# A change to a kernel

A Trainium2 kernel in raw Bass. Each change is traced through the code before it is run; then its result is given, and at the end why.

## The inputs

The reference program's inputs, by name, type and shape:

~~~text
L0_attn_hidden_states: float32 [1, 4096, 256]
L0_attn_Wq: float32 [256, 256]
L0_attn_bq: float32 [256]
L0_attn_Wk: float32 [256, 256]
L0_attn_bk: float32 [256]
L0_attn_Wv: float32 [256, 256]
L0_attn_bv: float32 [256]
L0_attn_Wo: float32 [256, 256]
L0_attn_bo: float32 [256]
L0_attn_rel_W: float32 [3, 512]
L0_attn_rel_b: float32 [3]
L0_attn_logical_bias: float32 [16, 3]
L0_attn_gate_W: float32 [16, 256]
L0_attn_gate_b: float32 [16]
L0_ffn_Wg: float32 [256, 8]
L0_ffn_W1: float32 [8, 256, 1024]
L0_ffn_b1: float32 [8, 1024]
L0_ffn_W2: float32 [8, 1024, 256]
L0_ffn_b2: float32 [8, 256]
~~~

## The kernel

This version passes the check below. Parts that the changes do not touch are left out, as marked.

~~~python
from contextlib import ExitStack
import concourse.bass as bass
from concourse import mybir
F32 = mybir.dt.float32
F16 = mybir.dt.float16
U32 = mybir.dt.uint32
I32 = mybir.dt.int32
ALU = mybir.AluOpType
ACT = mybir.ActivationFunctionType
AX = mybir.AxisListType
P = 128
S, D, H, HD = 4096, 256, 16, 16
NT = S // P
# ... lines 14 to 16 left out
NB, BI = 8, 8
IS = P // 2
PARTS = 4
JU = 512
UNITS = S // JU
# ... lines 22 to 25 left out
E, F, TOP = 8, 1024, 2
FT = F // P
TB = 512
# ... lines 29 to 38 stand in the diff
PAIRN = PAIRS * MXU
MX_RING = 3
AHEAD = 16
# ... lines 42 to 66 left out
def identity_into(nc, pool, t, zeroed, made):
    nc.gpsimd.memset(t, 0.0).then_inc(zeroed, 1)
    pool.wait_ge(zeroed, 1)
    nc.gpsimd.affine_select(out=t, in_=t, compare_op=ALU.not_equal, fill=1.0, base=0,
                            pattern=[[-1, P]], channel_multiplier=1).then_inc(made, 1)
def project_inputs(nc, kst, vp, hidden, wqT, bq, wkT, bk, wvT, bv, relT, rel_b, lbT, gwT, gate_b,
                   q_dram, c_dram, const_dram, dj_dram):
    with ExitStack() as ctx:
        def sb(name, shape, dt=F32):
            return ctx.enter_context(nc.sbuf_tensor("a_" + name, shape, dt))
        def sem(name):
            return ctx.enter_context(nc.semaphore("a_" + name))
        ps = ctx.enter_context(nc.psum_tensor("a_ps", [P, 8, 512], F32))
# ... lines 80 to 107 left out
        x_in = [sem(f"x_in{q}") for q in range(4)]
        w_in, zeroed, ident_made, ones_made = (sem(n) for n in ("w_in", "zeroed", "ident_made", "ones_made"))
        dve_step, q_scaled = sem("dve_step"), sem("q_scaled")
        var_done, std_done, xn_done, wts_done = (sem(n) for n in ("var_done", "std_done", "xn_done", "wts_done"))
        pe_job, act_job, dve_job, hi_done = sem("pe_job"), sem("act_job"), sem("dve_job"), sem("hi_done")
        dj_out = [sem("dj_out0"), sem("dj_out1")]
        ez_done, consts_done, c_done = sem("ez_done"), sem("consts_done"), sem("c_done")
        stored = sem("stored")
        k_filled = {2: sem("k_filled2"), 3: sem("k_filled3")}
# ... lines 117 to 135 left out
        def _(sp):
            for q in range(4):
                sp.dma_start(x[:, 8 * q:8 * q + 8, :],
                             hidden.rearrange("o (t p) d -> (o p) t d", p=P)[:, 8 * q:8 * q + 8, :]).then_inc(x_in[q], 16)
# ... lines 140 to 274 left out
        def _(act):
# ... lines 276 to 293 left out
            def job(n):
# ... lines 295 to 307 left out
                if kind == "T":
                    nc.scalar.copy(xnT[:, j % 2, (j // 2) * 512:(j // 2) * 512 + 512], ps[:, n % 8, :]).then_inc(act_job, 1)
                if kind == "DJ":
                    if j >= 2:
                        act.wait_ge(dj_out[j % 2], 16 * (j // 2))
                    nc.scalar.copy(dj32[:, j % 2, :], ps[0:4, n % 8, :]).then_inc(act_job, 1)
# ... lines 314 to 328 left out
            for n in range(done, len(kinds)):
                if kinds[n] == ("DJ", 0):
                    act.wait_ge(dve_job, dve_before(n))
                    nc.scalar.activation(gate[:, :, :], g[:, :, 0:H], ACT.Exp, scale=-1.0).then_inc(ez_done, 1)
                job(n)
        @block.tensor
        def _(pe):
            pe.wait_ge(ident_made, 1)
            for n, (kind, j) in enumerate(kinds):
# ... lines 338 to 340 left out
                if kind == "T":
                    c, tb = j % 2, j // 2
                    pe.wait_ge(xn_done, 4 * tb + 4)
# ... lines 344 to 376 left out
def attend(nc, kst, vp, dj_dram, q_dram, c_dram, const_dram, m_dram, att_dram, xs_dram):
    with ExitStack() as ctx:
        def sb(name, shape, dt=F32):
            return ctx.enter_context(nc.sbuf_tensor("b_" + name, shape, dt))
        def sem(name):
            return ctx.enter_context(nc.semaphore("b_" + name))
# ... lines 383 to 397 left out
        rhi = sb("rhi", [P, 4, JU], F16)
        rlo = sb("rlo", [P, 4, JU], F16)
        mxp = sb("mxp", [P, H, MXU])
        mrow = sb("mrow", [P, H])
        m16 = sb("m16", [P, H], F16)
# ... lines 403 to 409 stand in the diff
                 "d_ready", "e_ready", "sum_ready", "ln_ready", "r_ready", "hi_ready", "lo_ready",
                 "r_in0", "r_in1",
                 "acc_read", "o_turned", "att_step", "att_made", "att_out", "sp_waited", "pool_waited", "zeros_made", "zero_out")
        s = {n: sem(n) for n in names}
# ... lines 414 to 421 left out
        def sp_dj(sp, u):
            sp.dma_start(dj[:, u].rearrange("p n j -> p (n j)"),
                         dj_dram[u].rearrange("(k n) j -> k (n j)", k=2).unsqueeze(1).broadcast_to([2, IS, 2 * JU])).then_inc(s[f"dj_in{min(u // 2, 1)}"], 16)
        def sp_consts(sp, x, par):
# ... lines 426 to 434 left out
            sp.dma_start(bound[:, par],
                         const_dram[bass.ds(x, 1)].rearrange("o p n -> (o p) n")[:, 4:4 + H]).then_inc(s[f"const_in{par}"], 16)
# ... lines 437 to 453 left out
        def sp_m_in(sp, x, par):
            sp.wait_ge(s["m_out"], 16 * x + 16)
            waited(sp)
            for side in range(2):
# ... lines 458 to 466 stand in the diff
            sp.wait_ge(s["cval_zeroed"], 1)
            for x in range(2):
                sp_consts(sp, x, x)
            for u in range(2):
                sp_dj(sp, u)
            sp_q(sp, 1, 1, 1)
# ... lines 473 to 479 stand in the diff
                sp_r(sp, 0, 0, side, range(3))
            sp_m_out(sp, 0)
            sp_m_in(sp, 0, 0)
            def chunk(c, par, nth, last, slot4):
                more = not last and not (isinstance(c, int) and c + 2 >= NT)
                for u in range(UNITS):
                    for step, (side, parts) in enumerate(((0, (0, 1)), (0, (2,)), (1, (0,)), (1, (1, 2)))):
# ... lines 487 to 489 left out
                        if u + 1 < UNITS:
# ... lines 491 to 494 left out
                            sp_m_out(sp, c + 1)
                        if u == M_UNIT and step == 2 and not last:
# ... lines 497 to 504 stand in the diff
                        sp_consts(sp, c + 2, par)
# ... lines 506 to 512 stand in the diff
                pool.wait_ge(s["m_in"], 32 * (x + 1))
                if not (isinstance(x, int) and x < 2):
                    pool.wait_ge(s["scores_ready"], STEPS * (x - 1))
            nc.gpsimd.tensor_tensor(cm[:, par, half],
                                    cval[:, par, :, half:H:2].unsqueeze(3).broadcast_to([P, NB, PAIRS, BI]),
                                    eye[:, :].unsqueeze(1).unsqueeze(1).broadcast_to([P, NB, PAIRS, BI]),
                                    ALU.mult).then_inc(s["c_made"], 1)
        def pool_sum(pool, x, g):
            n = 16 * x + g
            pool.wait_ge(s["e_ready"], n + 1)
            nc.gpsimd.tensor_tensor(ex[:, g % 2, 0], ex[:, g % 2, 0], ex[:, g % 2, 1], ALU.add).then_inc(s["sum_ready"], 1)
        def pool_parts(pool, x, g):
            u, n = g // 2, 16 * x + g
            pool.wait_ge(s["r_ready"], n + 1)
            if not (isinstance(x, int) and x == 0 and u < 2):
                pool.wait_ge(s[f"r_in{u % 2}"], 96 * (UNITS // 2 * x + u // 2))
# ... lines 529 to 532 left out
            nc.gpsimd.tensor_tensor(rlo[:, slot], ex[:, g % 2, 0], rhi[:, slot], ALU.subtract).then_inc(s["lo_ready"], 1)
        @block.gpsimd
        def _(pool):
# ... lines 536 to 542 stand in the diff
                pool.wait_ge(s["eye_made"], n + 1)
                nc.gpsimd.affine_select(out=eye[:, :], in_=eye[:, :], compare_op=ALU.not_equal, fill=1.0,
                                        base=-row, pattern=[[-PARTS, BI]], channel_multiplier=1).then_inc(s["eye_made"], 1)
# ... lines 546 to 565 left out
        def act_r_exp(act, x, n):
# ... lines 567 to 570 left out
            nc.scalar.activation(ex[:, k].rearrange("p n j -> p (n j)"), dl[:, k].rearrange("p n j -> p (n j)"),
                                 ACT.Exp).then_inc(s["e_ready"], 1)
        def act_r_inv(act, x, n):
# ... lines 574 to 577 left out
            nc.scalar.activation(ex[:, k, 0], ex[:, k, 0], ACT.Exp, scale=-1.0).then_inc(s["r_ready"], 1)
        @block.scalar
        def _(act):
# ... lines 581 to 584 left out
            def chunk(c, par, nth, last, slot4):
                for jt in range(NT):
                    for half in range(2):
                        act.wait_ge(s["scores_ready"], STEPS * c + 2 * jt + half + 1)
                        nc.scalar.activation(pr[:, jt % 2, half, :], sc[:, half].rearrange("p a b -> p (a b)"),
                                             ACT.Exp).then_inc(s["p_ready"], 1)
# ... lines 591 to 596 left out
        def dve_d(dve, x, par, nth, g, n):
            u, side = g // 2, g % 2
            if g == 0 and n == 0:
                dve.wait_ge(s[f"const_in{par}"], 80 * nth)
# ... lines 601 to 610 left out
        def dve_m(dve, x, par, nth):
            dve.wait_ge(s["mx_used"], 2 * PAIRN * (x + 1))
            nc.vector.tensor_reduce(mrow[:, :], mxp[:, :, :], AX.X, ALU.max).then_inc(s["m_step"], 1)
# ... lines 614 to 616 left out
            nc.vector.scalar_tensor_tensor(out=m16[:, :], in0=mrow[:, :], scalar=-1.0, in1=bound[:, par],
                                           op0=ALU.mult, op1=ALU.subtract).then_inc(s["m_neg"], 1)
# ... lines 619 to 622 left out
        def dve_out(dve, c):
            dve.wait_ge(s["o_turned"], c + 1)
            t = mx[:, OUT_BANK, :].rearrange("p (g w) -> p g w", w=32)
            nc.vector.reciprocal(rl[:, :], t[:, :, HD]).then_inc(s["att_step"], 1)
            dve.wait_ge(s["att_step"], c + 1)
            dve.wait_ge(s["att_out"], 16 * c + 16)
            nc.vector.tensor_tensor(att[:, :, :], t[:, :, 0:HD], rl[:, :].unsqueeze(2).broadcast_to([P, H, HD]),
                                    ALU.mult).then_inc(s["att_made"], 1)
# ... lines 631 to 670 left out
        def pe_relation(pe, c, par, jt, half):
# ... lines 672 to 674 left out
            if jt % 4 == 0 and half == 0:
                pe.wait_ge(s[f"r_in{u % 2}"], 96 * (UNITS // 2 * c + u // 2 + 1))
# ... lines 677 to 701 left out
        def pe_pair(pe, x, par, nth, slot4, n, bank):
            pair, j0 = n // MXU, n % MXU * 512
            if n == 0:
                pe.wait_ge(s[f"q_in{par}"], 32 * nth)
# ... lines 706 to 737 left out
        def _(pe):
# ... lines 739 to 746 left out
            def chunk(c, par, nth, last, slot4):
                more = not last and not (isinstance(c, int) and c + 2 >= NT)
                for jt in range(NT):
# ... lines 750 to 753 left out
                    pe_step_pair(pe, c, par, nth, slot4, jt, 0, last, more)
                    pe_pv(pe, c, jt)
                    pe_step_pair(pe, c, par, nth, slot4, jt, 1, last, more)
                    if jt == OUT_AT:
# ... lines 758 to 764 stand in the diff
        def sem(name):
# ... lines 766 to 777 stand in the diff
        ident = sb("ident", [P, P])
        earlier = sb("earlier", [P, P])
# ... lines 780 to 784 left out
        lg = sb("lg", [P, NT, E])
        top = sb("top", [P, NT, 8])
        topi = sb("topi", [P, NT, 8], U32)
# ... lines 788 to 796 stand in the diff
        here = sb("here", [P, E])
        base = sb("base", [P, E])
        steps8 = sb("steps8", [P, 8])
        cmp = sb("cmp", [P, E, 8])
        below = sb("below", [P, E, E])
        nblk = sb("nblk", [P, E])
        first_blk = sb("first_blk", [P, E])
        slot = sb("slot", [P, NT, E])
        slot_r = sb("slot_r", [P, TOP, NT, E])
        pos_f = sb("pos_f", [P, TOP, NT])
        pos = sb("pos", [P, TOP, NT], U32)
        blk_cmp = sb("blk_cmp", [1, NBLK, E])
        blk_f = sb("blk_f", [1, NBLK])
        blk_s = sb("blk_s", [1, NBLK, E])
# ... lines 811 to 843 stand in the diff
            return sp.value_load(blk_r[0:1, b:b + 1], min_val=0, max_val=ROOMS - 1)
# ... lines 845 to 850 stand in the diff
        def fetch_first(sp, b):
            par = b % 2
            e = sp.value_load(blk_e[0:1, b:b + 1], min_val=0, max_val=E - 1)
            if b >= 1:
                sp.wait_ge(s["w1_lo"], b)
            if b >= 4:
                sp.wait_ge(s["relu_done"], FT * (b - 3))
            sp.dma_start(w1r[:, :].rearrange("p (c f) -> p c f", c=KC),
                         w1[bass.ds(e, 1)].rearrange("o (c p) f -> p (o c) f", p=P)).then_inc(s[f"w1_in{par}"], 16)
            sp.dma_start(b1b[:, b % 4], b1[bass.ds(e, 1)].rearrange("o (p f) -> (o p) f", f=FT)).then_inc(s[f"w1_in{par}"], 16)
        def fetch_second(sp, b):
            par = b % 2
            e = sp.value_load(blk_e[0:1, b:b + 1], min_val=0, max_val=E - 1)
            if b >= 1:
                sp.wait_ge(s["w2_lo"], b)
            if b >= 4:
# ... lines 867 to 876 stand in the diff
                             (wgs[:, :, :], wg.rearrange("(c p) n -> p c n", p=P)),
                             (bob[:, :], bo.partition_broadcast(P))):
                sp.dma_start(dst, src).then_inc(s["w_in"], 16)
            for q in range(4):
# ... lines 881 to 914 stand in the diff
            pool.wait_ge(s["ones_made"], 2)
            nc.gpsimd.affine_select(out=earlier[:, :], in_=ones[:, :], compare_op=ALU.is_gt, fill=0.0, base=0,
                                    pattern=[[1, P]], channel_multiplier=-1).then_inc(s["tri_made"], 1)
            pool.wait_ge(s["w_in"], 16 * N_W)
            for t in range(0, NT, 4):
                if t % 8 == 0:
                    pool.wait_ge(s[f"h_in{t // 8}"], 16)
                nc.gpsimd.tensor_tensor(x1[:, t:t + 4, :], x1[:, t:t + 4, :],
                                        bob[:, :].unsqueeze(1).broadcast_to([P, 4, D]), ALU.add).then_inc(s["bias_added"], 1)
            for t in range(NT):
# ... lines 925 to 950 stand in the diff
                t = GT * g + 2 * j
                dve.wait_ge(s["projected"], 2 * g + j + 1)
                nc.vector.tensor_tensor(x1[:, t:t + 2, :], x1[:, t:t + 2, :], ps[:, 2 + j, :].rearrange("p (t d) -> p t d", t=2),
                                        ALU.add).then_inc(s["x1_added"], 1)
        def variances(dve, g, links):
            tiles = range(GT * g, GT * g + GT)
            for j in range(2):
                dve.wait_ge(s["x1_added"], 2 * g + j + 1)
                for t in tiles[2 * j:2 * j + 2]:
                    links(nc.vector.bn_stats(stats[:, t], x1[:, t]), t == tiles[-1])
            for t in tiles:
                links(nc.vector.bn_aggr(mv[:, t], stats[:, t]), t == tiles[-1])
            nc.vector.tensor_scalar(rstd[:, GT * g:GT * g + GT], mv[:, GT * g:GT * g + GT, 1], EPS, None,
                                    ALU.add).then_inc(s["var_done"], 1)
        def normalise(dve, g, links):
            dve.wait_ge(s["std_done"], g + 1)
            links(nc.vector.reciprocal(rstd[:, GT * g:GT * g + GT], std[:, GT * g:GT * g + GT]), True)
            for t in range(GT * g, GT * g + GT):
# ... lines 969 to 975 stand in the diff
            nc.vector.tensor_tensor(below[:, :, :], iota_f[:, 0:E].unsqueeze(2).broadcast_to([P, E, E]),
                                    iota_f[:, 0:E].unsqueeze(1).broadcast_to([P, E, E]), ALU.is_gt).then_inc(s["base_made"], 1)
            dve.wait_ge(s["base_made"], 3)
        def choose(dve, g, links):
            tiles = slice(GT * g, GT * g + GT)
            dve.wait_ge(s["gated"], g + 1)
            nc.vector.tensor_copy(lg[:, tiles, :], ps[:, 6, 0:GT * E].rearrange("p (t e) -> p t e", e=E)).then_inc(s["lg_read"], 1)
            dve.wait_ge(s["lg_read"], g + 1)
            for t in range(GT * g, GT * g + GT):
                nc.vector.max(out=top[:, t], in_=lg[:, t]).then_inc(s["top_done"], 1)
# ... lines 986 to 992 stand in the diff
            for r in range(TOP):
                links(nc.vector.tensor_tensor(chosen[:, r, tiles], experts_b, topf[:, tiles, r:r + 1].broadcast_to([P, GT, E]),
                                              ALU.is_equal), r == TOP - 1)
            links(nc.vector.tensor_tensor(mask[:, tiles, :], chosen[:, 0, tiles], chosen[:, 1, tiles], ALU.add), True)
            if g == 0:
                dve.wait_ge(s["ones_made"], 2)
            nc.vector.tensor_reduce(here[:, :], mask[:, tiles, :].rearrange("p t e -> p e t"), AX.X, ALU.add).then_inc(s["mask_made"], 1)
            dve.wait_ge(s["mask_made"], 2 * g + 1)
            nc.vector.tensor_tensor(seen[:, g + 1], seen[:, g], here[:, :], ALU.add).then_inc(s["mask_made"], 1)
            dve.wait_ge(s["mask_made"], 2 * g + 2)
        def place(dve, g, links):
            tiles = slice(GT * g, GT * g + GT)
            dve.wait_ge(s["ranked"], g + 1)
            nc.vector.tensor_tensor(slot[:, tiles, :], ps[:, 7, 0:GT * E].rearrange("p (t e) -> p t e", e=E),
                                    base[:, :].unsqueeze(1).broadcast_to([P, GT, E]), ALU.add).then_inc(s["rank_read"], 1)
            dve.wait_ge(s["rank_read"], g + 1)
# ... lines 1009 to 1012 left out
            nc.vector.tensor_copy(pos[:, :, tiles], pos_f[:, :, tiles]).then_inc(s["pos_made"], 1)
        def blocks(dve, links):
            dve.wait_ge(s["totals_done"], 1)
# ... lines 1016 to 1024 left out
            links(nc.vector.tensor_reduce(blk_f[:, :], blk_cmp[:, :, :], AX.X, ALU.add), False)
            links(nc.vector.tensor_tensor(blk_s[:, :, :], blk_cmp[:, :, :], first, ALU.mult), True)
            links(nc.vector.tensor_reduce(blk_i[:, :], blk_s[:, :, :], AX.X, ALU.max), False)
            links(nc.vector.tensor_scalar(blk_f[:, :], blk_f[:, :], -1.0, None, ALU.add), True)
            nc.vector.tensor_copy(blk_e[:, :], blk_f[:, :]).then_inc(s["blk_made"], 1)
            links(nc.vector.tensor_tensor(blk_i[:, :], iota_f[0:1, :], blk_i[:, :], ALU.subtract), True)
# ... lines 1031 to 1053 stand in the diff
                                        ALU.subtract).then_inc(s["x_lo"], 1)
        def split_h(dve, b, f):
            n = b * FT + f
            dve.wait_ge(s["relu_done"], n + 1)
            nc.vector.tensor_copy(hT[:, b % 2, 0, f], h32[:, n % 2]).then_inc(s["h_split"], 1)
            dve.wait_ge(s["h_split"], 2 * n + 1)
            nc.vector.tensor_tensor(hT[:, b % 2, 1, f], h32[:, n % 2], hT[:, b % 2, 0, f],
                                    ALU.subtract).then_inc(s["h_split"], 1)
        def add_bias(dve, b, t):
            par, nth = b % 2, b // 2
# ... lines 1064 to 1073 stand in the diff
            def links(ins, wait):
                chain[0] += 1
                ins.then_inc(s["dve_step"], 1)
                if wait:
                    dve.wait_ge(s["dve_step"], chain[0])
            constants(dve, links)
            for step in range(GROUPS + 2):
                if step < GROUPS:
                    add_projection(dve, step)
                    variances(dve, step, links)
                if 1 <= step <= GROUPS:
                    choose(dve, step - 1, links)
                if step < GROUPS:
                    normalise(dve, step, links)
# ... lines 1088 to 1095 stand in the diff
                for i in range(BT):
                    if b < NBLK:
                        if b >= 2 and i == 0:
                            dve.wait_ge(s["down_done"], BT * (b - 1))
                        for f in range(i * FT // BT, (i + 1) * FT // BT):
                            split_h(dve, b, f)
                    if b + 1 < NBLK and i == 2:
# ... lines 1103 to 1119 stand in the diff
            for c in range(KC):
                act.wait_ge(s["x_turned"], KC * b + c + 1)
                nc.scalar.copy(xT[:, b % 2, 0, c], ps[:, 6 + c, :]).then_inc(s["x_hi"], 1)
        @block.scalar
        def _(act):
            for step in range(GROUPS + 1):
                if step < GROUPS:
                    for c in range(KC):
                        act.wait_ge(s["a_turned"], 2 * step + c + 1)
                        nc.scalar.copy(aT[:, c, step * TB:step * TB + TB], ps[:, c, :]).then_inc(s["aT_act"], 1)
                if step >= 1:
                    g = step - 1
# ... lines 1132 to 1145 stand in the diff
                    act.wait_ge(s["up_done"], n + 1)
                    if n >= 2:
                        act.wait_ge(s["h_split"], 2 * (n - 1))
                    nc.scalar.activation(h32[:, n % 2], ps[:, n % 4, :], ACT.Relu, bias=b1b[:, b % 4, f:f + 1]).then_inc(
                        s["relu_done"], 1)
                    if f == 1 and b + 1 < NBLK:
                        if b >= 1:
                            act.wait_ge(s["up_done"], FT * b)
                        split_hi(act, b + 1, w1r, w1p, "w1_in", "w1_hi")
                    if f == 3:
# ... lines 1156 to 1163 stand in the diff
            if g:
                pe.wait_ge(s["aT_act"], KC * g)
            for c in range(KC):
                for t in range(GT):
                    ins = pe.transpose(ps[:, c, t * P:t * P + P], a[:, GT * g + t, c * P:c * P + P], ident[:, :])
                ins.then_inc(s["a_turned"], 1)
        def project(pe, g):
            pe.wait_ge(s["aT_act"], KC * g + KC)
            if g:
                pe.wait_ge(s["x1_added"], 2 * g)
# ... lines 1174 to 1180 left out
        def turn_normalised(pe, g):
            pe.wait_ge(s["xn_done"], GT * g + GT)
            if g:
                pe.wait_ge(s["xnT_done"], KC * g)
# ... lines 1185 to 1188 left out
        def gate(pe, g):
            pe.wait_ge(s["xnT_done"], KC * g + KC)
            if g:
                pe.wait_ge(s["lg_read"], g)
# ... lines 1193 to 1197 left out
            ins.then_inc(s["gated"], 1)
        def rank(pe, g):
            pe.wait_ge(s["mask_made"], 2 * g + 2)
            if g:
                pe.wait_ge(s["rank_read"], g)
            tiles = slice(GT * g, GT * g + GT)
# ... lines 1204 to 1212 left out
            ins.then_inc(s["ranked"], 1)
        def turn_x(pe, b):
            pe.wait_ge(s[f"x_in{b % 2}"], 16 * (b // 2) + 16)
            if b >= 1:
                pe.wait_ge(s["x_lo"], KC * b)
            for c in range(KC):
                for t in range(BT):
                    ins = pe.transpose(ps[:, 6 + c, t * P:t * P + P], xb[:, b % 2, t, c * P:c * P + P], ident[:, :])
                ins.then_inc(s["x_turned"], 1)
        parts = ((0, 0), (1, 0), (0, 1))
        def up(pe, b, f):
# ... lines 1224 to 1226 left out
            for c in range(KC):
                for wp, xp in parts:
                    ins = pe.matmul(ps[:, n % 4, :], w1p[:, b % 2, wp, c, f:F:FT], xT[:, b % 2, xp, c],
                                    start=(c == 0 and wp == 0 and xp == 0), stop=(c == KC - 1 and xp == 1))
            ins.then_inc(s["up_done"], 1)
# ... lines 1232 to 1238 stand in the diff
                                    w2p[:, b % 2, wp, f, :], start=(f == 0 and hp == 0 and wp == 0),
                                    stop=(f == FT - 1 and wp == 1))
            ins.then_inc(s["down_done"], 1)
        @block.tensor
        def _(pe):
# ... lines 1244 to 1257 left out
            pe.matmul(ps[:, 0, 0:E], ones[:, :], seen[:, GROUPS, :], start=True, stop=True).then_inc(s["totals_done"], 1)
            pe.wait_ge(s["lg_read"], GROUPS)
            pe.wait_ge(s["rank_read"], GROUPS)
            turn_x(pe, 0)
            pe.wait_ge(s["blk_made"], 2)
            for b in range(NBLK + 1):
                for i in range(BT):
                    if b < NBLK:
                        if i == 0:
                            pe.wait_ge(s["w1_lo"], b + 1)
                            pe.wait_ge(s["x_lo"], KC * (b + 1))
# ... lines 1269 to 1272 left out
                    if b > 0:
                        if i == 0:
                            pe.wait_ge(s["w2_lo"], b)
                            pe.wait_ge(s["h_split"], 2 * FT * b)
                        down(pe, b - 1, i)
def preln_attention_moe_kernel(nc, hidden, wqT, bq, wkT, bk, wvT, bv, woT, bo, relT, rel_b, lbT, gwT, gate_b,
                               wg, w1, b1, w2, b2, out):
    with ExitStack() as ctx:
        def dram(name, shape, dt=F32):
            return nc.dram_tensor(name, shape, dt, kind="Internal").ap()
        q_dram = dram("q_parts", (NT, 2, 2, HD, PAIRS, P), F16)
        c_dram = dram("c_values", (2, 2 * NB, 2, BI, NT, H), F16)
        dj_dram = dram("key_logits", (UNITS, 4, JU))
# ... lines 1286 to 1300 stand in the diff
        ("L0_attn_gate_W", True), ("L0_attn_gate_b", False), ("L0_ffn_Wg", False), ("L0_ffn_W1", False),
        ("L0_ffn_b1", False), ("L0_ffn_W2", False), ("L0_ffn_b2", False)]
def kernel(**inputs):
# ... lines 1304 to 1318 left out
~~~

## The check

Each version is built for the chip and then run in the instruction-level simulator with its race detector on. The run must end, and the outputs must be finite and agree with the reference within bounds. A version can fail by a data race, a semaphore race, a deadlock, NaN or inf, wrong values, a read of memory that it has not written, or a refusal by the build. The simulator fills memory that was never written with NaN and refuses most reads of bytes that still belong to an earlier tile. The race detector takes semaphore waits and drains, with what follows from them, as order. Queue order serves between TensorE's matmuls and transposes, except in the row-tile case below; on another engine it does not order a compute instruction's write after an earlier compute instruction's read, whatever the distance. It also counts as data races, when nothing orders them, two engines on one PSUM bank and 32-partition quadrant, reads included; two matmuls from different row tiles of one tiling mode into one bank and quadrant; and two Pool instructions in which different Q7 cores both read or both write the same 16 partitions, the cores being counted from each operand's start partition. A wait on an engine's compute instruction covers its earlier compute instructions. Most reads of SBUF or PSUM bytes last written under another tensor's name are refused, padding included.

## Change 1, to the kernel above

~~~diff
--- before.py
+++ after.py
@@ -29,10 +29,15 @@
 BT = TB // P
 NBLK = (TOP * S - E) // TB + E
 EB = S // TB
-ZR = 9
+DX = D + 2
+ZR = 2
+NOBODY = 1.0e6
+LOGIT_MAX = 87.0
 ROOMS = E * EB + EB
+ZP = ROOMS * TB // (NT * 8 * ZR)
 GT = 4
 GROUPS = NT // GT
+BR = 3
 EPS = 1e-5
 EXP_MAX = 43.0
 MXU = S // 512
@@ -403,7 +408,7 @@
         oT = sb("oT", [P, 4, P])
         rl = sb("rl", [P, H])
         att = sb("att", [P, H, HD])
-        zeros = sb("zeros", [P, D])
+        blank = sb("blank", [P, DX])
         names = ("zeroed", "ident_made", "eye_made", "cval_zeroed", "ones_made", "att_zeroed",
                  "q_in0", "q_in1", "m_out", "m_in", "dj_in0", "dj_in1", "const_in0", "const_in1", "cval_in0", "cval_in1", "c_made",
                  "scores_ready", "relation_done", "p_ready", "pv_done", "mx_ready", "mx_used", "m_step", "m_neg",
@@ -458,9 +463,9 @@
                 row = IS * side + PARTS - 1
                 sp.dma_start(cval[row:IS * side + IS // 2:PARTS, par],
                              m_dram.rearrange("(s b i) h -> s i b h", s=2, b=NB)[side]).then_inc(s["m_in"], 16)
-        def sp_zero(sp, c):
-            sp.dma_start(xs_dram.rearrange("(n p t) d -> n p t d", n=NT, p=P)[bass.ds(c, 1)].rearrange("o p t d -> (o p) t d"),
-                         zeros[:, :].unsqueeze(1).broadcast_to([P, ZR, D])).then_inc(s["zero_out"], 16)
+        def sp_blank(sp, c, u):
+            sp.dma_start(xs_dram.rearrange("(n u p t) d -> n u p t d", n=NT, u=UNITS, t=ZR)[bass.ds(c, 1), u].rearrange("o p t d -> (o p) t d"),
+                         blank[0:ZP].unsqueeze(1).broadcast_to([ZP, ZR, DX])).then_inc(s["zero_out"], 16)
         @block.sync
         def _(sp):
             sp_q(sp, 0, 0, 0)
@@ -473,7 +478,7 @@
             for u in range(2, UNITS):
                 sp_dj(sp, u)
             sp.wait_ge(s["att_zeroed"], 1)
-            sp.wait_ge(s["zeros_made"], 1)
+            sp.wait_ge(s["zeros_made"], 2)
             sp.dma_start(att_dram[0], att[:, :, :].rearrange("p h w -> p (h w)")).then_inc(s["att_out"], 16)
             sp.wait_ge(s["ones_made"], 1)
             for side in range(2):
@@ -497,8 +502,7 @@
                             sp_m_in(sp, c + 1, 1 - par)
                     if u == 1:
                         sp_att(sp, c)
-                    if u == 4:
-                        sp_zero(sp, c)
+                    sp_blank(sp, c, u)
                     if u == 2 and more:
                         sp_q(sp, c + 2, par, (slot4 + 2) % QR)
                     if u + 1 == UNITS and more:
@@ -506,7 +510,7 @@
             in_chunks(sp, chunk)
             sp_att(sp, NT)
             sp.wait_ge(s["att_out"], 16 * NT + 32)
-            sp.wait_ge(s["zero_out"], 16 * NT)
+            sp.wait_ge(s["zero_out"], 16 * NT * UNITS)
         def pool_c(pool, x, par, nth, half):
             if half == 0:
                 pool.wait_ge(s[f"cval_in{par}"], 96 * nth)
@@ -536,7 +540,9 @@
             identity_into(nc, pool, ident[:, :], s["zeroed"], s["ident_made"])
             nc.gpsimd.memset(cval[:, :, :, :], 0.0).then_inc(s["cval_zeroed"], 1)
             nc.gpsimd.memset(att[:, :, :], 0.0).then_inc(s["att_zeroed"], 1)
-            nc.gpsimd.memset(zeros[:, :], 0.0).then_inc(s["zeros_made"], 1)
+            nc.gpsimd.memset(blank[:, :], 0.0).then_inc(s["zeros_made"], 1)
+            pool.wait_ge(s["zeros_made"], 1)
+            nc.gpsimd.memset(blank[:, D:D + 1], NOBODY).then_inc(s["zeros_made"], 1)
             nc.gpsimd.memset(eye[:, :], 0.0).then_inc(s["eye_made"], 1)
             first_rows = [32 * m + part for m in range(4) for part in range(PARTS) if part < PARTS - 1 or m % 2 == 0]
             for n, row in enumerate(first_rows):
@@ -758,7 +764,7 @@
                         pe_out(pe, c, 2 * PAIRN * NT if last else 2 * PAIRN * c + START + 4 * jt + 2)
             in_chunks(pe, chunk)
             pe_out(pe, NT, 2 * PAIRN * NT)
-def experts(nc, hidden, woT, bo, wg, w1, b1, w2, b2, att_dram, xs_dram, ys_dram, out):
+def experts(nc, hidden, woT, bo, wg, w1, b1, w2, b2, att_dram, xs_dram, sum_dram, out):
     with ExitStack() as ctx:
         def sb(name, shape, dt=F32):
             return ctx.enter_context(nc.sbuf_tensor("c_" + name, shape, dt))
@@ -766,12 +772,13 @@
             return ctx.enter_context(nc.semaphore("c_" + name))
         ps = ctx.enter_context(nc.psum_tensor("c_ps", [P, 8, 512], F32))
         x1 = sb("x1", [P, NT, D])
-        a_room = sb("a", [P, NT * D])
-        a = a_room[:, :].rearrange("p (t d) -> p t d", t=NT)
-        hT = a_room[:, :].bitcast(F16).rearrange("p (o v f t) -> p o v f t", o=2, v=2, f=FT)
+        a_room = sb("a", [P, NT * DX])
+        a_rows = a_room[:, :].rearrange("p (t d) -> p t d", t=NT)
+        a = a_rows[:, :, 0:D]
+        b_rows = sb("b", [P, BR * GT, DX])
+        hT = a_room[:, 0:NT * D].bitcast(F16).rearrange("p (o v f t) -> p o v f t", o=2, v=2, f=FT)
         aT_room = sb("aT", [P, KC * S])
         aT = aT_room[:, :].rearrange("p (c s) -> p c s", c=KC)
-        picked = (aT_room[:, :].rearrange("p (t d) -> p t d", t=NT), a)
         wo = sb("wo", [P, KC, D])
         wgs = sb("wgs", [P, KC, E])
         bob = sb("bob", [P, D])
@@ -788,9 +795,12 @@
         topf = sb("topf", [P, NT, TOP])
         iota_i = sb("iota_i", [P, NBLK], I32)
         iota_f = sb("iota_f", [P, NBLK])
-        diff = sb("diff", [P, NT])
-        e_diff = sb("e_diff", [P, NT])
-        pw = sb("pw", [P, TOP, NT])
+        token_i = sb("token_i", [P, NT], I32)
+        spare_i = sb("spare_i", [P, BT], I32)
+        spare = sb("spare", [P, BT])
+        row_token = sb("row_token", [P, 4, BT], U32)
+        row_logit = sb("row_logit", [P, 4, BT])
+        row_w = sb("row_w", [P, 4, BT])
         chosen = sb("chosen", [P, TOP, NT, E])
         mask = sb("mask", [P, NT, E])
         seen = sb("seen", [P, GROUPS + 1, E])
@@ -811,33 +821,31 @@
         blk_i = sb("blk_i", [1, NBLK])
         blk_e = sb("blk_e", [1, NBLK], I32)
         blk_r = sb("blk_r", [1, NBLK], I32)
-        shift = sb("shift", [P, E])
-        back = sb("back", [P, TOP, NT], U32)
         w1r = sb("w1r", [P, KC * F])
         w2r = sb("w2r", [P, FT * D])
         w1p = sb("w1p", [P, 2, 2, KC, F], F16)
         w2p = sb("w2p", [P, 2, 2, FT, D], F16)
         b1b = sb("b1b", [P, 4, FT])
         b2b = sb("b2b", [P, 4, D])
-        xb = sb("xb", [P, 2, BT, D])
+        xb = sb("xb", [P, 2, BT, DX])
         xT = sb("xT", [P, 2, 2, KC, TB], F16)
         h32 = sb("h32", [P, 2, TB])
         y = sb("y", [P, 2, BT, D])
         names = ("w_in", "ident_made", "iota_made", "consts", "ones_made", "tri_made", "dve_step", "bias_added", "base_made",
                  "a_turned", "aT_act", "projected", "x1_added", "var_done", "std_done", "xn_done", "xn_turned",
-                 "xnT_done", "gated", "lg_read", "top_done", "diff_made", "exp_done", "mask_made", "ranked", "rank_read",
-                 "pos_made", "back_made", "totals_done", "blk_made", "xs_out", "x_turned", "x_hi", "x_lo",
+                 "xnT_done", "gated", "lg_read", "top_done", "diff_made", "tokens_made", "rows_twice", "mask_made", "ranked", "rank_read",
+                 "pos_made", "totals_done", "blk_made", "x_turned", "x_hi", "x_lo",
                  "w1_hi", "w1_lo", "w2_hi", "w2_lo", "up_done", "relu_done", "h_split", "down_done", "y_done",
-                 "added", "stored")
+                 "row_kept", "row_exp", "row_sum", "w_made", "y_sum", "sums_in", "stored")
         s = {n: sem(n) for n in names}
         for q in range(4):
             s[f"a_in{q}"] = sem(f"a_in{q}")
             s[f"h_in{q}"] = sem(f"h_in{q}")
+        for k in range(BR):
+            s[f"xs_out{k}"] = sem(f"xs_out{k}")
         for par in range(2):
             for n in ("w1_in", "w2_in", "x_in", "y_out"):
                 s[f"{n}{par}"] = sem(f"{n}{par}")
-        for g in range(GROUPS):
-            s[f"picked_in{g}"] = sem(f"picked_in{g}")
         N_W = 3
         block = ctx.enter_context(nc.Block())
         def room(sp, b):
@@ -845,6 +853,7 @@
         def fetch_x(sp, b):
             if b >= 2:
                 sp.wait_ge(s["x_turned"], KC * (b - 1))
+                sp.wait_ge(s["row_kept"], 2 * (b - 1))
             sp.dma_start(xb[:, b % 2].rearrange("p t d -> p (t d)"),
                          xs_dram.rearrange("(n p t) d -> n p (t d)", p=P, t=BT)[bass.ds(room(sp, b), 1)].rearrange("o p x -> (o p) x")
                          ).then_inc(s[f"x_in{b % 2}"], 16)
@@ -867,10 +876,6 @@
                 sp.wait_ge(s["y_done"], BT * (b - 3))
             sp.dma_start(w2r[:, :], w2[bass.ds(e, 1)].rearrange("o (p f) d -> (o p) (f d)", f=FT)).then_inc(s[f"w2_in{par}"], 16)
             sp.dma_start(b2b[:, b % 4], b2[bass.ds(e, 1)].broadcast_to([P, D])).then_inc(s[f"w2_in{par}"], 16)
-        def store(sp, b):
-            sp.wait_ge(s["y_done"], BT * (b + 1))
-            sp.dma_start(ys_dram[b * TB:b * TB + TB].rearrange("(p t) d -> p (t d)", t=BT),
-                         y[:, b % 2].rearrange("p t d -> p (t d)")).then_inc(s[f"y_out{b % 2}"], 16)
         @block.sync
         def _(sp):
             for dst, src in ((wo[:, :, :], woT.rearrange("(c p) n -> p c n", p=P)),
@@ -881,34 +886,49 @@
                 t = slice(8 * q, 8 * q + 8)
                 sp.dma_start(a[:, t, :], att_dram.rearrange("t p d -> p t d")[:, t, :]).then_inc(s[f"a_in{q}"], 16)
                 sp.dma_start(x1[:, t, :], hidden.rearrange("o (t p) d -> (o p) t d", p=P)[:, t, :]).then_inc(s[f"h_in{q}"], 16)
+            for q in range(4):
+                t = slice(8 * q, 8 * q + 8)
+                sp.wait_ge(s["x1_added"], 4 * q + 4)
+                sp.dma_start(sum_dram[0:S].rearrange("(t p) d -> p t d", p=P)[:, t, :], x1[:, t, :]).then_inc(s["sums_in"], 16)
+            sp.dma_start(sum_dram[S:S + TB].rearrange("(p t) d -> p t d", t=BT), x1[:, 0:BT, :]).then_inc(s["sums_in"], 16)
             sp.wait_ge(s["blk_made"], 2)
             fetch_first(sp, 0)
             fetch_second(sp, 0)
-            sp.wait_ge(s["xs_out"], 16 * TOP * NT)
-            for b in range(NBLK + 3):
+            for k in range(BR):
+                sp.wait_ge(s[f"xs_out{k}"], 16 * TOP * GT * ((GROUPS + BR - 1 - k) // BR))
+            for b in range(NBLK + 1):
                 if b < NBLK:
                     fetch_x(sp, b)
                 if 1 <= b < NBLK:
                     fetch_first(sp, b)
-                if 2 <= b <= NBLK:
+                if b >= 2:
                     fetch_second(sp, b - 1)
-                if b >= 3:
-                    store(sp, b - 3)
-            for g in range(GROUPS):
-                t = slice(g * GT, g * GT + GT)
-                sp.wait_ge(s["added"], TOP * GT * (g + 1))
-                sp.dma_start(out.rearrange("o (t p) d -> (o p) t d", p=P)[:, t, :], x1[:, t, :]).then_inc(s["stored"], 16)
-            sp.wait_ge(s["stored"], 16 * GROUPS)
+            for par in range(2):
+                sp.wait_ge(s[f"y_out{par}"], 16 * BT * ((NBLK + 1 - par) // 2))
+            sp.dma_start(out.rearrange("o (p t) d -> (o p) (t d)", p=P),
+                         sum_dram[0:S].rearrange("(p t) d -> p (t d)", p=P)).then_inc(s["stored"], 16)
+            sp.wait_ge(s["stored"], 16)
         def split_lo(eng, unit, b, raw, parts, hi, lo):
             eng.wait_ge(s[hi], b + 1)
             unit.tensor_tensor(parts[:, b % 2, 1].rearrange("p a b -> p (a b)"), raw[:, :],
                                     parts[:, b % 2, 0].rearrange("p a b -> p (a b)"), ALU.subtract).then_inc(s[lo], 1)
+        def add_rows(pool, b):
+            if b >= 1:
+                pool.wait_ge(s[f"y_out{(b - 1) % 2}"], 16 * BT * ((b - 1) // 2 + 1))
+            pool.wait_ge(s["row_kept"], 2 * (b + 1))
+            for t in range(BT):
+                pool.wait_ge(s["y_done"], BT * b + t + 1)
+                nc.gpsimd.indirect_dma_start(
+                    out=sum_dram, out_offset=bass.IndirectOffsetOnAxis(ap=row_token[:, b % 4, t:t + 1], axis=0),
+                    in_=y[:, b % 2, t, :], in_offset=None, compute_op=ALU.add).then_inc(s[f"y_out{b % 2}"], 16)
         @block.gpsimd
         def _(pool):
             nc.gpsimd.memset(ident[:, :], 0.0).then_inc(s["consts"], 1)
             nc.gpsimd.memset(ones[:, :], 1.0).then_inc(s["ones_made"], 1)
             nc.gpsimd.memset(seen[:, 0, :], 0.0).then_inc(s["ones_made"], 1)
             nc.gpsimd.iota(iota_i[:, :], pattern=[[1, NBLK]], base=0, channel_multiplier=0).then_inc(s["iota_made"], 1)
+            nc.gpsimd.iota(token_i[:, :], pattern=[[P, NT]], base=0, channel_multiplier=1).then_inc(s["iota_made"], 1)
+            nc.gpsimd.iota(spare_i[:, :], pattern=[[1, BT]], base=S, channel_multiplier=BT).then_inc(s["iota_made"], 1)
             pool.wait_ge(s["consts"], 1)
             nc.gpsimd.affine_select(out=ident[:, :], in_=ident[:, :], compare_op=ALU.not_equal, fill=1.0, base=0,
                                     pattern=[[-1, P]], channel_multiplier=1).then_inc(s["ident_made"], 1)
@@ -925,26 +945,23 @@
                 if t % GT == 0:
                     pool.wait_ge(s["xn_done"], t + GT)
                     pool.wait_ge(s["pos_made"], t // GT + 1)
+                    pool.wait_ge(s["diff_made"], 2 * (t // GT + 1))
+                    pool.wait_ge(s["rows_twice"], t // GT + 1)
                 for r in range(TOP):
                     nc.gpsimd.indirect_dma_start(
                         out=xs_dram, out_offset=bass.IndirectOffsetOnAxis(ap=pos[:, r, t:t + 1], axis=0),
-                        in_=a[:, t, :], in_offset=None).then_inc(s["xs_out"], 16)
+                        in_=b_rows[:, t % (BR * GT), :] if r else a_rows[:, t, :], in_offset=None).then_inc(s[f"xs_out{t // GT % BR}"], 16)
+            pool.wait_ge(s["sums_in"], 16 * 5)
             for b in range(NBLK):
                 if b + 1 < NBLK:
                     if b == 0:
                         pool.wait_ge(s["w1_lo"], 1)
                     split_lo(pool, nc.gpsimd, b + 1, w1r, w1p, "w1_hi", "w1_lo")
                 split_lo(pool, nc.gpsimd, b, w2r, w2p, "w2_hi", "w2_lo")
-            pool.wait_ge(s["back_made"], 1)
-            pool.wait_ge(s["down_done"], BT * NBLK)
-            pool.wait_ge(s["y_out0"], 16 * ((NBLK + 1) // 2))
-            pool.wait_ge(s["y_out1"], 16 * (NBLK // 2))
-            for t in range(NT):
-                for r in range(TOP):
-                    nc.gpsimd.indirect_dma_start(
-                        out=picked[r][:, t, :], out_offset=None, in_=ys_dram,
-                        in_offset=bass.IndirectOffsetOnAxis(ap=back[:, r, t:t + 1], axis=0)).then_inc(
-                            s[f"picked_in{t // GT}"], 16)
+                if b >= 2:
+                    add_rows(pool, b - 2)
+            for b in (NBLK - 2, NBLK - 1):
+                add_rows(pool, b)
         def add_projection(dve, g):
             dve.wait_ge(s["bias_added"], g + 1)
             for j in range(2):
@@ -969,7 +986,9 @@
                 nc.vector.tensor_scalar(a[:, t], x1[:, t], mv[:, t, 0:1], rstd[:, t:t + 1], ALU.subtract,
                                         ALU.mult).then_inc(s["xn_done"], 1)
         def constants(dve, links):
-            dve.wait_ge(s["iota_made"], 1)
+            dve.wait_ge(s["iota_made"], 3)
+            nc.vector.tensor_copy(a_rows[:, :, D], token_i[:, :]).then_inc(s["tokens_made"], 1)
+            links(nc.vector.tensor_copy(spare[:, :], spare_i[:, :]), False)
             links(nc.vector.tensor_copy(iota_f[:, :], iota_i[:, :]), True)
             nc.vector.tensor_scalar(base[:, :], iota_f[:, 0:E], float(S), None, ALU.mult).then_inc(s["base_made"], 1)
             nc.vector.tensor_scalar(steps8[:, :], iota_f[:, 0:8], float(TB), None, ALU.mult).then_inc(s["base_made"], 1)
@@ -986,7 +1005,11 @@
             dve.wait_ge(s["top_done"], 2 * GT * g + GT)
             for t in range(GT * g, GT * g + GT):
                 nc.vector.max_index(topi[:, t], top[:, t], lg[:, t]).then_inc(s["top_done"], 1)
-            nc.vector.tensor_tensor(diff[:, tiles], top[:, tiles, 1], top[:, tiles, 0], ALU.subtract).then_inc(s["diff_made"], 1)
+            nc.vector.tensor_tensor(a_rows[:, tiles, D + 1], top[:, tiles, 1], top[:, tiles, 0], ALU.subtract).then_inc(s["diff_made"], 1)
+            if g >= BR:
+                dve.wait_ge(s[f"xs_out{g % BR}"], 16 * TOP * GT * (g // BR))
+            twice = slice(GT * (g % BR), GT * (g % BR) + GT)
+            nc.vector.tensor_tensor(b_rows[:, twice, D + 1], top[:, tiles, 0], top[:, tiles, 1], ALU.subtract).then_inc(s["diff_made"], 1)
             dve.wait_ge(s["top_done"], 2 * GT * g + 2 * GT)
             links(nc.vector.tensor_copy(topf[:, tiles, :], topi[:, tiles, 0:TOP]), True)
             experts_b = iota_f[:, 0:E].unsqueeze(1).broadcast_to([P, GT, E])
@@ -1031,23 +1054,17 @@
             links(nc.vector.scalar_tensor_tensor(out=blk_i[:, :], in0=blk_f[:, :], scalar=float(EB), in1=blk_i[:, :],
                                                  op0=ALU.mult, op1=ALU.add), True)
             nc.vector.tensor_copy(blk_r[:, :], blk_i[:, :]).then_inc(s["blk_made"], 1)
-        def shares(dve, links):
-            dve.wait_ge(s["exp_done"], 1)
-            links(nc.vector.tensor_scalar(diff[:, :], e_diff[:, :], 1.0, None, ALU.add), True)
-            links(nc.vector.reciprocal(pw[:, 0], diff[:, :]), True)
-            links(nc.vector.tensor_tensor(pw[:, 1], e_diff[:, :], pw[:, 0], ALU.mult), True)
-        def places_back(dve, links):
-            links(nc.vector.scalar_tensor_tensor(out=shift[:, :], in0=first_blk[:, :], scalar=float(TB), in1=base[:, :],
-                                                 op0=ALU.mult, op1=ALU.subtract), True)
-            for r in range(TOP):
-                links(nc.vector.tensor_tensor(slot_r[:, r], chosen[:, r], shift[:, :].unsqueeze(1).broadcast_to([P, NT, E]),
-                                              ALU.mult), r == TOP - 1)
-            for r in range(TOP):
-                links(nc.vector.tensor_reduce(diff[:, :] if r else e_diff[:, :], slot_r[:, r], AX.X, ALU.add), r == TOP - 1)
-            for r in range(TOP):
-                links(nc.vector.tensor_tensor(pos_f[:, r], pos_f[:, r], diff[:, :] if r else e_diff[:, :], ALU.add), r == TOP - 1)
-            nc.vector.tensor_copy(back[:, :, :], pos_f[:, :, :]).then_inc(s["back_made"], 1)
+        def keep_rows(dve, b):
+            dve.wait_ge(s[f"x_in{b % 2}"], 16 * (b // 2) + 16)
+            nc.vector.tensor_tensor(row_token[:, b % 4], xb[:, b % 2, :, D], spare[:, :], ALU.min).then_inc(s["row_kept"], 1)
+            nc.vector.tensor_scalar(row_logit[:, b % 4], xb[:, b % 2, :, D + 1], LOGIT_MAX, None, ALU.min).then_inc(s["row_kept"], 1)
+        def weigh_rows(dve, b):
+            dve.wait_ge(s["row_exp"], b + 1)
+            nc.vector.tensor_scalar(row_w[:, b % 4], row_w[:, b % 4], 1.0, None, ALU.add).then_inc(s["row_sum"], 1)
+            dve.wait_ge(s["row_sum"], b + 1)
+            nc.vector.reciprocal(row_w[:, b % 4], row_w[:, b % 4]).then_inc(s["w_made"], 1)
         def split_x(dve, b):
+            keep_rows(dve, b)
             for c in range(KC):
                 dve.wait_ge(s["x_hi"], KC * b + c + 1)
                 nc.vector.tensor_tensor(xT[:, b % 2, 1, c], ps[:, 6 + c, :], xT[:, b % 2, 0, c],
@@ -1064,10 +1081,11 @@
             if t == 0:
                 dve.wait_ge(s[f"w2_in{par}"], 32 * nth + 32)
                 if nth:
-                    dve.wait_ge(s[f"y_out{par}"], 16 * nth)
+                    dve.wait_ge(s[f"y_out{par}"], 16 * BT * nth)
+                weigh_rows(dve, b)
             d = BT * b + t
             dve.wait_ge(s["down_done"], d + 1)
-            nc.vector.tensor_tensor(y[:, par, t], ps[:, 4 + d % 2, 0:D], b2b[:, b % 4], ALU.add).then_inc(s["y_done"], 1)
+            nc.vector.tensor_tensor(y[:, par, t], ps[:, 4 + d % 2, 0:D], b2b[:, b % 4], ALU.add).then_inc(s["y_sum"], 1)
         @block.vector
         def _(dve):
             chain = [0]
@@ -1088,8 +1106,6 @@
                 if step >= 2:
                     place(dve, step - 2, links)
             blocks(dve, links)
-            shares(dve, links)
-            places_back(dve, links)
             split_lo(dve, nc.vector, 0, w1r, w1p, "w1_hi", "w1_lo")
             split_x(dve, 0)
             for b in range(NBLK + 1):
@@ -1103,17 +1119,16 @@
                         split_x(dve, b + 1)
                     if b > 0:
                         add_bias(dve, b - 1, i)
-            for g in range(GROUPS):
-                dve.wait_ge(s[f"picked_in{g}"], 16 * TOP * GT)
-                for r in range(TOP):
-                    if r:
-                        dve.wait_ge(s["added"], TOP * GT * g + GT)
-                    for t in range(g * GT, g * GT + GT):
-                        nc.vector.scalar_tensor_tensor(out=x1[:, t], in0=picked[r][:, t], scalar=pw[:, r, t:t + 1],
-                                                       in1=x1[:, t], op0=ALU.mult, op1=ALU.add).then_inc(s["added"], 1)
         def split_hi(act, b, raw, parts, arrived, hi):
             act.wait_ge(s[f"{arrived}{b % 2}"], 32 * (b // 2) + 32)
             nc.scalar.copy(parts[:, b % 2, 0].rearrange("p a b -> p (a b)"), raw[:, :]).then_inc(s[hi], 1)
+        def row_exp(act, b):
+            act.wait_ge(s["row_kept"], 2 * (b + 1))
+            nc.scalar.activation(row_w[:, b % 4], row_logit[:, b % 4], ACT.Exp).then_inc(s["row_exp"], 1)
+        def scale_rows(act, b, t):
+            act.wait_ge(s["w_made"], b + 1)
+            act.wait_ge(s["y_sum"], BT * b + t + 1)
+            nc.scalar.activation(y[:, b % 2, t], y[:, b % 2, t], ACT.Copy, scale=row_w[:, b % 4, t:t + 1]).then_inc(s["y_done"], 1)
         def take_x(act, b):
             if b >= 2:
                 act.wait_ge(s["up_done"], FT * (b - 1))
@@ -1132,14 +1147,20 @@
                     for c in range(KC):
                         act.wait_ge(s["xn_turned"], 2 * g + c + 1)
                         nc.scalar.copy(aT[:, c, g * TB:g * TB + TB], ps[:, 4 + c, :]).then_inc(s["xnT_done"], 1)
+                    if g == 0:
+                        act.wait_ge(s["tokens_made"], 1)
+                    if g >= BR:
+                        act.wait_ge(s[f"xs_out{g % BR}"], 16 * TOP * GT * (g // BR))
+                    act.wait_ge(s["xn_done"], GT * g + GT)
+                    nc.scalar.copy(b_rows[:, GT * (g % BR):GT * (g % BR) + GT, 0:D + 1],
+                                   a_rows[:, GT * g:GT * g + GT, 0:D + 1]).then_inc(s["rows_twice"], 1)
                 if step < GROUPS:
                     act.wait_ge(s["var_done"], step + 1)
                     nc.scalar.activation(std[:, GT * step:GT * step + GT], rstd[:, GT * step:GT * step + GT],
                                          ACT.Sqrt).then_inc(s["std_done"], 1)
-            act.wait_ge(s["diff_made"], GROUPS)
-            nc.scalar.activation(e_diff[:, :], diff[:, :], ACT.Exp).then_inc(s["exp_done"], 1)
             split_hi(act, 0, w1r, w1p, "w1_in", "w1_hi")
             take_x(act, 0)
+            row_exp(act, 0)
             for b in range(NBLK):
                 for f in range(FT):
                     n = b * FT + f
@@ -1156,8 +1177,17 @@
                         if b >= 2:
                             act.wait_ge(s["down_done"], BT * (b - 1))
                         split_hi(act, b, w2r, w2p, "w2_in", "w2_hi")
+                    if f in (1, 3) and b >= 2:
+                        scale_rows(act, b - 2, 2 + f // 2)
+                    if f in (5, 7) and b >= 1:
+                        scale_rows(act, b - 1, f // 2 - 2)
                 if b + 1 < NBLK:
                     take_x(act, b + 1)
+                    row_exp(act, b + 1)
+            for t in (2, 3):
+                scale_rows(act, NBLK - 2, t)
+            for t in range(BT):
+                scale_rows(act, NBLK - 1, t)
         def turn_attention(pe, g):
             if g % 2 == 0:
                 pe.wait_ge(s[f"a_in{g // 2}"], 16)
@@ -1232,7 +1262,7 @@
         def down(pe, b, t):
             d = BT * b + t
             if d >= 2:
-                pe.wait_ge(s["y_done"], d - 1)
+                pe.wait_ge(s["y_sum"], d - 1)
             for f in range(FT):
                 for hp, wp in parts:
                     ins = pe.matmul(ps[:, 4 + d % 2, 0:D], hT[:, b % 2, hp, f, t * P:t * P + P],
@@ -1286,15 +1316,15 @@
         const_dram = dram("query_consts", (NT, P, H + 4))
         m_dram = dram("row_bounds", (P, H), F16)
         att_dram = dram("attention_out", (NT + 1, P, D))
-        xs_dram = dram("expert_tokens", (ROOMS * TB, D))
+        xs_dram = dram("expert_tokens", (ROOMS * TB, DX))
         with ExitStack() as attention:
             kst = attention.enter_context(nc.sbuf_tensor("kst", [P, PAIRS, S], F16))
             vp = attention.enter_context(nc.sbuf_tensor("vp", [P, NT, VPAD], F32))
             project_inputs(nc, kst, vp, hidden, wqT, bq, wkT, bk, wvT, bv, relT, rel_b, lbT, gwT, gate_b,
                            q_dram, c_dram, const_dram, dj_dram)
             attend(nc, kst, vp, dj_dram, q_dram, c_dram, const_dram, m_dram, att_dram, xs_dram)
-        ys_dram = dram("expert_results", (NBLK * TB, D))
-        experts(nc, hidden, woT, bo, wg, w1, b1, w2, b2, att_dram[1:NT + 1], xs_dram, ys_dram, out)
+        sum_dram = dram("sums", (S + TB, D))
+        experts(nc, hidden, woT, bo, wg, w1, b1, w2, b2, att_dram[1:NT + 1], xs_dram, sum_dram, out)
 _INS = [("L0_attn_hidden_states", False), ("L0_attn_Wq", True), ("L0_attn_bq", False), ("L0_attn_Wk", True),
         ("L0_attn_bk", False), ("L0_attn_Wv", True), ("L0_attn_bv", False), ("L0_attn_Wo", True),
         ("L0_attn_bo", False), ("L0_attn_rel_W", True), ("L0_attn_rel_b", False), ("L0_attn_logical_bias", True),
~~~

### Trace

1. The hunks in order.
- Constants: DX=258, ZR=2, ZP=72*512/(32*8*2)=72, BR=3.
- `zeros` becomes `blank` [P,258]. `sp_zero` becomes `sp_blank`, once per unit. `zeros_made` is 2, `zero_out` 16*32*8.
- `a_room` grows to 258 columns, `b_rows` holds 12 tiles, and `picked` goes.
- Tokens, spare rows, `row_token`, `row_logit` and `row_w` are new. `diff`, `e_diff`, `pw`, `shift` and `back` go.
- `xs_out` splits in three. `row_kept`, `y_sum` and `sums_in` appear.
- SP writes x1 into `sum_dram`. Pool adds block results there by indirect accumulate.
- ACT duplicates rows, makes exponentials and scales y. PE `down` now waits on `y_sum`.

2. Does `sp_blank` cover xs_dram? It has 72*512=36864 rows, and 32*8*72*2=36864. The call sits in the unit loop, outside the step loop, so each (c,u) runs once and the final wait of 4096 matches. Column D is set to 1e6 after `pool.wait_ge(s["zeros_made"], 1)`, and SP waits for 2. Every row, padding included, is written with token 1e6 and logit 0.

3. Does SBUF fit in the last phase? In bytes: x1 32768, a 33024, b 12384 and aT 32768 make 110944. wo, wgs, bob, ident and earlier bring 115104. The unprinted lines probably hold ones, stats, mv, rstd and std, about 1792: 116896. lg, top, topi, topf, the iotas, token, spare and row buffers reach 120760. chosen through pos reach 128376, and the blk buffers 130216. The raw weights reach 146600, the split weights 179368 and the biases 183592. xb at 8256 makes 191848, xT 200040, h32 204136, y 212328. The usable figure in the Trainium skill's SBUF page is about 208 KiB, or 212992. A few hundred bytes remain, so it fits, narrowly, and five lines are an estimate.

4. Are a_rows filled before the scatters? Columns 0..255 come from `normalise` (`xn_done`). Column 256 is `tensor_copy(a_rows[:, :, D], token_i)`, earlier on DVE than any `pos_made`. Column 257 is under `diff_made`, which Pool awaits at 2*(g+1). b_rows gets columns 0..256 from ACT (`rows_twice`) and 257 from DVE. The slot 4*(g%3)+t%4 equals t%12.

5. Is b_rows reused safely? At g=3 ACT and DVE both wait `xs_out0` >= 16*2*4*1=128, group 0's eight scatters. Group 3's scatters need those same engines' increments, so they cannot supply the count. At g=6 the value is 256. SP's totals are 384, 384 and 256 for 3, 3 and 2 groups, which match.

6. Can that wait deadlock? choose(3) runs in DVE step 4. Group 0's scatter needs place(0), in step 2, and ACT's copy of group 0 at its step 1. choose(7) in step 8 needs group 4, placed in step 6. ACT step g+1 needs place(g-3) from DVE step g-1, which relies on nothing later from ACT. No cycle.

7. hT overlays a_rows. Its first write follows relu, up, x_in and SP's three xs_out waits, and the scatters in turn follow `rows_twice`. Both of these readers are finished. The view is 16384 fp16 elements, the product 2*2*8*512.

8. The sums: `x1_added` rises by 2 per group, and eight tiles are two groups, so 4q+4 is right. Nothing rewrites x1 afterwards. Five DMAs give 80, which Pool waits for. The spare rows 4096..4607 are initialised from finite x1.

9. Are accumulates in one block distinct? Four DMAs fly together without a wait, and the Trainium skill's DMA page warns that overlapping accumulates lose data. A block belongs to one expert and a token's two experts differ, so real tokens do not repeat. Padding takes min(1e6, 4096+4p+t), unique per row. Between blocks, add_rows(b) waits for all 64 counts of b-1, e.g. `y_out0` >= 64 for b=1. Row (p,t) of xb is column t*128+p of xT and partition p of down tile t, so token and result agree.

10. The ring of four: keep_rows(b) overwrites the offsets of b-4. It runs in DVE iteration b-1 at i=2. At i=0 of that iteration add_bias(b-2,0) waited for the full y_out of b-4; for b=4 that is `y_out0` >= 64. This covers the DMA read.

11. ACT's own write after read on row_w: row_exp(4) overwrites slot 0, which scale_rows(0,t) read, and ACT queue order does not serve here. row_exp(4) waits `row_kept` >= 10. That follows DVE's y_out wait, hence Pool's DMAs, hence `y_done` of block 0. The order is transitive and closed. row_logit is freed by weigh_rows, which waits on `row_exp`.

12. xb reuse: fetch_x(2) needs `row_kept` >= 2 and `x_turned` >= 2, so both readers of block 0 are done. y reuse waits for 64*nth. ACT scales after `y_sum`, and Pool sends after `y_done`. The PSUM bank of `down` is freed by DVE's read, which `y_sum` d-1 marks.

13. Does the ACT, DVE, PE, Pool loop stall? Middle iteration b: DVE at i=2 does split_h 4,5, then split_x(b+1) needs take_x, which ACT issues after f=7 and after scale_rows(b-1,0) and (b-1,1). Those need add_bias at i=0 and i=1, already issued. Relu f=7 needs h_split through f=5, also done. Tiles 2 and 3 are scaled in ACT iteration b+1 at f=1,3, after DVE's i=2,3. keep_rows(b+1) precedes the x_hi wait, so row_exp(b+1) is served.

14. DVE iteration b at i=0 needs y_out of b-3. Pool sends it in iteration b-1, after ACT iteration b-1 reaches f=3. ACT gets there with only DVE iteration b-1, whose own need is b-4. SP's fetch_second(b-1) needs y_done of b-5, earlier still. In the last trip, add_bias(22,0) needs block 20, sent by Pool iteration 22. The tail scales 21's tiles 2,3, then all of 22, keeping `y_done` in order. SP waits 64*12 and 64*11 for 23 blocks.

15. Values: top-1 rows carry l1-l0 and duplicates l0-l1. 1/(1+exp(.)) gives each softmax share, and the cap at 87 keeps exp finite. Token value 128t+p matches `sum_dram`'s (t p) order, and the flat copy to out keeps it.

16. Operands: Pool touches only SBUF and DRAM. The accumulating DMA is issued from GpSimd, as the DMA page requires. The ACT scale is an fp32 [P,1]. The fp32 min into uint32 is exact here.

17. No fault stands. The riskiest new access is ACT's overwrite of `row_w[:, b % 4]`, closed by `act.wait_ge(s["row_kept"], 2 * (b + 1))` through `dve.wait_ge(s[f"y_out{par}"], 16 * BT * nth)`. What remains is the narrow SBUF margin and the detector's treatment of the four concurrent accumulates. The forecast is that the check will be passed.

Verdict before the run: it passes the check (chance of passing: 80 in 100).

### Result

The version passed the check. It also gave the right result on a Trainium2 chip.

## Why change 1 passed

A near version failed with a semaphore race:

~~~text
SemaphoreRace: Activation (I-74027) waits for semaphore $199 c_xs_out >= 128, which can be met by Pool (I-71482) (incremented it to 16), Pool (I-71485) (incremented it to 32), Pool (I-71488) (incremented it to 48), Pool (I-71491) (incremented it to 64), Pool (I-71494) (incremented it to 80), Pool (I-71497) (incremented it to 96), Pool (I-71500) (incremented it to 112), Pool (I-71503) (incremented it to 128) and also by Pool (I-71510) (incremented it to 144), Pool (I-71513) (incremented it to 160), Pool (I-71516) (incremented it to 176), Pool (I-71519) (incremented it to 192), Pool (I-71522) (incremented it to 208), Pool (I-71525) (incremented it to 224), Pool (I-71528) (incremented it to 240 [cut]
~~~

From that version to this one (the hunks that bear on the fault; one other is left out):

~~~diff
--- before.py
+++ after.py
@@ -842,4 +842,6 @@
             s[f"a_in{q}"] = sem(f"a_in{q}")
             s[f"h_in{q}"] = sem(f"h_in{q}")
+        for k in range(BR):
+            s[f"xs_out{k}"] = sem(f"xs_out{k}")
         for par in range(2):
             for n in ("w1_in", "w2_in", "x_in", "y_out"):
@@ -893,5 +895,6 @@
             fetch_first(sp, 0)
             fetch_second(sp, 0)
-            sp.wait_ge(s["xs_out"], 16 * TOP * NT)
+            for k in range(BR):
+                sp.wait_ge(s[f"xs_out{k}"], 16 * TOP * GT * ((GROUPS + BR - 1 - k) // BR))
             for b in range(NBLK + 1):
                 if b < NBLK:
@@ -948,5 +951,5 @@
                     nc.gpsimd.indirect_dma_start(
                         out=xs_dram, out_offset=bass.IndirectOffsetOnAxis(ap=pos[:, r, t:t + 1], axis=0),
-                        in_=b_rows[:, t % (BR * GT), :] if r else a_rows[:, t, :], in_offset=None).then_inc(s["xs_out"], 16)
+                        in_=b_rows[:, t % (BR * GT), :] if r else a_rows[:, t, :], in_offset=None).then_inc(s[f"xs_out{t // GT % BR}"], 16)
             pool.wait_ge(s["sums_in"], 16 * 5)
             for b in range(NBLK):
@@ -1005,5 +1008,5 @@
             nc.vector.tensor_tensor(a_rows[:, tiles, D + 1], top[:, tiles, 1], top[:, tiles, 0], ALU.subtract).then_inc(s["diff_made"], 1)
             if g >= BR:
-                dve.wait_ge(s["xs_out"], 16 * TOP * GT * (g - BR + 1))
+                dve.wait_ge(s[f"xs_out{g % BR}"], 16 * TOP * GT * (g // BR))
             twice = slice(GT * (g % BR), GT * (g % BR) + GT)
             nc.vector.tensor_tensor(b_rows[:, twice, D + 1], top[:, tiles, 0], top[:, tiles, 1], ALU.subtract).then_inc(s["diff_made"], 1)
@@ -1148,5 +1151,5 @@
                         act.wait_ge(s["tokens_made"], 1)
                     if g >= BR:
-                        act.wait_ge(s["xs_out"], 16 * TOP * GT * (g - BR + 1))
+                        act.wait_ge(s[f"xs_out{g % BR}"], 16 * TOP * GT * (g // BR))
                     act.wait_ge(s["xn_done"], GT * g + GT)
                     nc.scalar.copy(b_rows[:, GT * (g % BR):GT * (g % BR) + GT, 0:D + 1],
@@ -1175,12 +1178,13 @@
                             act.wait_ge(s["down_done"], BT * (b - 1))
                         split_hi(act, b, w2r, w2p, "w2_in", "w2_hi")
-                    if f == 1 and b >= 2:
-                        scale_rows(act, b - 2, BT - 1)
-                    if f % 2 and f > 1 and b >= 1:
-                        scale_rows(act, b - 1, f // 2 - 1)
+                    if f in (1, 3) and b >= 2:
+                        scale_rows(act, b - 2, 2 + f // 2)
+                    if f in (5, 7) and b >= 1:
+                        scale_rows(act, b - 1, f // 2 - 2)
                 if b + 1 < NBLK:
                     take_x(act, b + 1)
                     row_exp(act, b + 1)
-            scale_rows(act, NBLK - 2, BT - 1)
+            for t in (2, 3):
+                scale_rows(act, NBLK - 2, t)
             for t in range(BT):
                 scale_rows(act, NBLK - 1, t)
~~~

The place most likely to break is the three-deep reuse of `b_rows`. At g=3, ACT and DVE overwrite group 0's slots once `xs_out0` reaches 16·2·4·1 = 128. Those are exactly group 0's eight scatters. The next increments of `xs_out0` come from group 3, and Pool issues those only after `rows_twice` >= 4 and `diff_made` >= 8, which both follow the two waits. No other increments can meet them.

The near version had one `xs_out`. Its message shows ACT's wait for 128 met by Pool's increments 16 to 128, and also by 144 onward. The latter begin with group 1's scatters (144 is the ninth), which of ACT's copies need only `rows_twice` >= 2, so nothing holds them behind ACT's wait at g=3 or behind the completion of group 0's scatters. The rule is in the message, and the DMA page gives the chip's reason: DMAs in flight that share a semaphore can fill the count before the earlier one has landed.

The ACT schedule matters too. The near version's `scale_rows(act, b - 1, f // 2 - 1)` at f=7 asks for tile 2. Its `y_sum` comes from `add_bias` at i=2, behind `split_x(b + 1)`, which waits for `take_x`, which ACT issues after f=7. By the code that is a cycle at b=1, hidden behind the race (not run). `f // 2 - 2` asks for tile 1, already issued at i=1.

The trace in hindsight. Step 5 decides it: the 128 count, and group 3's scatters depending on the waiting engines. Step 13 closes the ACT and DVE order at f=7. Recounted: 384, 384 and 256 for `xs_out0` to `xs_out2`; 23 blocks give 64·12 and 64·11; the space sum is 212328 bytes, a few hundred below the usable about 208 KiB. Step 3 rests on about 1792 bytes of left-out declarations; the build accepted the total. The pass settles the doubt over the detector and the four concurrent accumulates, and the separate run on the chip gave the right result.

To carry over. When a ring of buffers is freed by DMA completions, check for each wait that no later DMA can add to the same semaphore before the wait has passed, unless it is ordered after the completions that the wait counts. When work is interleaved on one engine, check that each wait's producer does not stand behind something that engine issues later.
